# A change to a kernel

A Trainium2 kernel in raw Bass. Each change is traced through the code before it is run; then its result is given, and at the end why.

## The inputs

From the reference program:

~~~python
kernel_name = 'mk_conv_attn_hybrid_d4_conv_nchw512_r4_17e2eb'
~~~

The reference program's inputs, by name, type and shape:

~~~text
x: float32 [2, 128, 32, 32]
L0_conv_bn1_g: float32 [128]
L0_conv_bn1_b: float32 [128]
L0_conv_bn2_g: float32 [128]
L0_conv_bn2_b: float32 [128]
L0_conv_qw: float32 [8, 16, 16]
L0_conv_kw: float32 [8, 16, 16]
L0_conv_vw: float32 [8, 16, 16]
L0_conv_out_w: float32 [128, 128]
L0_conv_out_b: float32 [128]
L0_conv_off_dw_w: float32 [16, 1, 6, 6]
L0_conv_off_dw_b: float32 [16]
L0_conv_off_pw_w: float32 [2, 16]
L0_conv_cpb_w1: float32 [2, 32]
L0_conv_cpb_b1: float32 [32]
L0_conv_cpb_w2: float32 [32, 32]
L0_conv_cpb_b2: float32 [32]
L0_conv_cpb_w3: float32 [32, 1]
L0_conv_cpb_b3: float32 [1]
L0_conv_mlp_w1: float32 [512, 128]
L0_conv_mlp_b1: float32 [512]
L0_conv_mlp_w2: float32 [128, 512]
L0_conv_mlp_b2: float32 [128]
L1_conv_gn_w: float32 [128]
L1_conv_gn_b: float32 [128]
L1_conv_wq: float32 [128, 128]
L1_conv_bq: float32 [128]
L1_conv_wk: float32 [128, 128]
L1_conv_bk: float32 [128]
L1_conv_wv: float32 [128, 128]
L1_conv_bv: float32 [128]
L1_conv_wo: float32 [128, 128]
L1_conv_bo: float32 [128]
L2_attn_W_qkv: float32 [128, 384]
L2_attn_rel_table: float32 [257, 16]
L2_attn_W_out: float32 [128, 128]
L2_attn_b_out: float32 [128]
L2_ffn_W1: float32 [512, 128]
L2_ffn_b1: float32 [512]
L2_ffn_W2: float32 [512, 512]
L2_ffn_b2: float32 [512]
L2_ffn_W3: float32 [128, 512]
L2_ffn_b3: float32 [128]
L3_attn_Wq: float32 [64, 128]
L3_attn_Wk: float32 [64, 128]
L3_attn_Wv: float32 [128, 128]
L3_attn_Wg: float32 [128, 128]
L3_attn_Wgk1: float32 [16, 128]
L3_attn_Wgk2: float32 [64, 16]
L3_attn_bgk2: float32 [64]
L3_attn_g_norm_w: float32 [32]
L3_attn_Wo: float32 [128, 128]
L3_ffn_expert_sel: float32 [32, 128]
L3_ffn_keys: float32 [32, 128, 32]
L3_ffn_values: float32 [32, 32, 128]
~~~

## The kernel

This version passes the check below. Parts that the changes do not touch are left out, as marked.

~~~python
from contextlib import ExitStack
import numpy as np
import concourse.bass as bass
from concourse import mybir
F32 = mybir.dt.float32
I32 = mybir.dt.int32
ALU = mybir.AluOpType
ACT = mybir.ActivationFunctionType
AX = mybir.AxisListType
P = 128
NB = 2
PIX = 1024
T = NB * PIX
CH = 512
NCH = T // CH
BN_SCALE = float(1.0 / np.sqrt(np.float32(1.0 + 1e-5)))
class Stage:
# ... lines 18 to 20 left out
    def sb(self, name, shape, dt=F32):
        return self.ctx.enter_context(self.nc.sbuf_tensor(name, shape, dt))
    def sem(self, name):
        if name not in self.sems:
            self.sems[name] = self.nc.alloc_semaphore(name)
        return self.sems[name]
# ... lines 27 to 36 left out
        self.eng, self.sem, self.n = eng, sem, 0
# ... lines 38 to 41 left out
def bc(ap, axis, n):
    shape = list(ap.shape)
    ap = ap.unsqueeze(axis)
    shape.insert(axis, n)
    return ap.broadcast_to(shape)
class Pack:
    def __init__(self):
        self.parts, self.at, self.n = [], {}, 0
    def add(self, name, a):
        a = a.reshape(a.shape[0], -1)
        full = np.zeros((P, a.shape[1]), np.float32)
        full[: a.shape[0]] = a
        self.at[name] = (self.n, a.shape[0], a.shape[1])
        self.parts.append(full)
        self.n += a.shape[1]
    def array(self):
        return np.ascontiguousarray(np.concatenate(self.parts, axis=1))
# ... lines 59 to 71 left out
HID = 32
PAIRS = HEADS // 2
BATCHES = 8
HALF = PIX // 2
GCOLS = NB * HEADS * KEYS
def block_diag(w):
    g, o, i = w.shape
    full = np.zeros((g * i, g * o), w.dtype)
# ... lines 80 to 82 left out
def l0_pack(w):
    p = Pack()
    L = lambda n: w["L0_conv_" + n]
# ... lines 86 to 94 left out
    w1 = np.zeros((2, NB, PAIRS, 2, 2, 2, PAIRS, 2, 2, 2, HID), np.float32)
    for c in range(2):
        for q in range(PAIRS):
            for g in range(2):
                for half in range(2):
                    for low in range(2):
                        w1[c, :, q, g, half, low, q, low, g, half] = L("cpb_w1")[c]
    p.add("cpb_w1", w1.reshape(P, HEADS * P))
    p.add("cpb_w2", np.tile(L("cpb_w2"), (4, 1)))
    w3 = np.zeros((4, HID, BATCHES, HID), np.float32)
    for j in range(4):
        for n in range(BATCHES):
            w3[j, :, n, 4 * n + j] = L("cpb_w3")[:, 0]
    p.add("cpb_w3", w3.reshape(P, BATCHES * HID))
# ... lines 109 to 111 left out
    p.add("ident", np.eye(P, dtype=np.float32))
    p.add("quarter", np.repeat(np.concatenate([np.eye(4), -np.eye(4)[:, NB:]], axis=1).astype(np.float32), 32, axis=0))
    p.add("gmask", np.repeat(np.eye(HEADS, dtype=np.float32), DH, axis=0))
    ar = np.arange(KEYS)
    p.add("kgrid", np.tile(np.stack([ar % HK, ar // HK]).astype(np.float32).reshape(1, 2 * KEYS), (P, 1)))
    cq = (np.float32(2.0) * np.arange(HW, dtype=np.float32) / np.float32(HW - 1) - np.float32(1.0)).astype(np.float32)
    p.add("qgrid", np.tile(cq.reshape(1, HW), (P, 1)))
    rows = np.arange(P)
    p.add("minus_x", -(rows % HW + 0.5).astype(np.float32).reshape(P, 1))
    p.add("minus_y", np.stack([-(4 * c + rows // HW + 0.5) for c in range(8)], axis=1).astype(np.float32))
# ... lines 122 to 124 left out
    L = lambda n: w["L0_conv_" + n]
# ... lines 126 to 131 left out
def l0_prepare(nc, X, PS, W, loaded, KM, VT, Q, A, B, NF, SPARE, x_in):
    with ExitStack() as ctx:
        st = Stage(nc, ctx)
        sb, sem = st.sb, st.sem
        s1 = sb("l0_s1", [P, 1])
        part = lambda at, n: SPARE[:, at:at + n]
        XN = part(0, T)
# ... lines 139 to 156 left out
        F = XN.rearrange("p (r n) -> p r n", n=HALF)
# ... lines 158 to 163 left out
        def _(dve):
# ... lines 165 to 187 left out
            link(dve.tensor_tensor(offm[:], bc(off[:], 2, HEADS), bc(bc(W["gmask"], 1, NB), 3, KEYS), ALU.mult))
            dve.sem_inc(sem("offm"), 1)
            dve.wait_ge(sem("tanh"), 1)
            for c in range(2):
                grid = bc(W["kgrid"][:, c * KEYS:(c + 1) * KEYS], 1, NB * HEADS)
# ... lines 193 to 196 left out
            link(dve.tensor_tensor(sel, V.rearrange("p c g (t k) -> p (c g) k t", t=4),
                                   bc(W["ident"].rearrange("p (g t) -> p g t", t=4), 2, 16), ALU.mult))
            link(dve.tensor_reduce(own[:], sel.rearrange("p g k t -> p k g t"), AX.XY, ALU.add))
            link(dve.tensor_tensor(pos[:], bc(W["qgrid"], 1, 16), bc(own[:], 2, HW), ALU.subtract))
# ... lines 201 to 214 left out
            for b in range(NB):
                for c in range(2):
                    q = NB * c + b
                    dve.scalar_tensor_tensor(F[:, q], sgn[:], W["quarter"][:, q:q + 1], mag[:], ALU.mult,
# ... lines 219 to 226 left out
            for b in range(NB):
                dve.tensor_tensor(kvm[:, b], PS[:, 4 + b].rearrange("p (g k) -> p g k", g=HEADS),
                                  bc(W["gmask"], 2, KEYS), ALU.mult).then_inc(sem("kvm"), 1)
# ... lines 230 to 235 left out
            for b in range(NB):
                m = bc(W["gmask"], 2, KEYS)
                dve.tensor_tensor(vm[:, b], bc(PS[:, 7, b * KEYS:(b + 1) * KEYS], 1, HEADS), m,
                                  ALU.mult).then_inc(sem("vm"), 1)
                dve.scalar_tensor_tensor(KM[:, b], bc(PS[:, 6, b * KEYS:(b + 1) * KEYS], 1, HEADS), DH ** -0.5, m,
# ... lines 241 to 244 left out
        def _(act):
# ... lines 246 to 258 left out
            act.activation(off[:].rearrange("p b k -> p (b k)"), conv[:].rearrange("p b y x -> p (b y x)"), ACT.Gelu,
                           bias=W["off_dw_b"]).then_inc(sem("off"), 1)
            act.wait_ge(sem("shift"), 1)
            act.activation(V.rearrange("p c g k -> p (c g k)"), PS[:, 4:8].rearrange("p a n -> p (a n)"),
                           ACT.Tanh).then_inc(sem("tanh"), 1)
            act.wait_ge(sem("pixels"), 1)
            act.activation(hy[:, 0], PX[:, 0], ACT.Abs, bias=W["minus_x"]).then_inc(sem("ax"), 1)
            act.wait_ge(sem("ax"), 1)
            act.activation(hx[:], hy[:, 0], ACT.Relu, bias=1.0, scale=-1.0).then_inc(sem("hx"), 1)
            act.wait_ge(sem("hx"), 1)
            def hat(c):
                if c >= 2:
                    act.wait_ge(sem("wt"), c - 1)
                act.activation(hy[:, c % 2], PX[:, 1], ACT.Abs, bias=W["minus_y"][:, c:c + 1]).then_inc(sem("ay"), 1)
                act.wait_ge(sem("ay"), c + 1)
                act.activation(hy[:, c % 2], hy[:, c % 2], ACT.Relu, bias=1.0, scale=-1.0).then_inc(sem("hy"), 1)
            def a_out(n):
                act.wait_ge(sem("ab"), n + 1)
                act.activation(A[:, n // 2, (n % 2) * 16:(n % 2) * 16 + 16].rearrange("p u q -> p (u q)"),
                               PS[:, 2 * (n % 2)], ACT.Identity, bias=W["cpb_b1"]).then_inc(sem("a_out"), 1)
# ... lines 279 to 286 left out
            act.activation(mag[:], mag[:], ACT.Ln, bias=1.0).then_inc(sem("logs"), 1)
# ... lines 288 to 300 left out
        def _(pe):
# ... lines 302 to 304 left out
            for n in range(16):
                if n % 4 == 0:
                    pe.wait_ge(sem("q_flat"), n // 4 + 1)
                ins = pe.transpose(PS[:, n // 4, (n % 4) * P:(n % 4 + 1) * P], XN[:, n * P:(n + 1) * P], W["ident"])
# ... lines 309 to 324 left out
            def layer1(n):
# ... lines 326 to 329 left out
                for c in range(2):
                    if g == 0:
                        pe.wait_ge(sem("f"), NB * b + c + 1)
                    ins = pe.matmul(PS[:, 2 * (n % 2) + c], W["cpb_w1"][:, g * P:(g + 1) * P], F[:, NB * c + b],
# ... lines 334 to 347 left out
            for n in range(NB * PAIRS):
                ins = pe.transpose(PS[:, 4 + n // 4, (n % 4) * P:(n % 4 + 1) * P],
                                   vm[:, n // 4, 2 * (n % 4):2 * (n % 4) + 2].rearrange("p g k -> p (g k)"), W["ident"])
# ... lines 351 to 354 left out
def reg_wait(eng, sem, value, passed):
    eng.wait_ge(sem, value)
    eng.sem_inc(passed, 1)
def l0_scores(nc, PS, W, KM, Q, A, WORK, NF, SALL):
    with ExitStack() as ctx:
        st = Stage(nc, ctx)
        sb, sem = st.sb, st.sem
# ... lines 362 to 378 left out
        def _(pool):
            for c in range(CYCLES):
# ... lines 381 to 385 left out
                pool.tensor_tensor(image(H1R[:, c % 3]), bc(a, 2, 16), bc(b, 3, HW), ALU.add).then_inc(sem("added"), 1)
        @block.scalar
        def _(act):
            act.wait_ge(sem("negb2"), 1)
            act.wait_ge(sem("c"), 2)
            act.activation(NEGC[:, :, PAIRS:].rearrange("p j n i y -> p j (n i y)"), PS[:, 4:8], ACT.Identity,
                           bias=negb2[:], scale=-1.0).then_inc(sem("negc_act"), 1)
# ... lines 393 to 398 left out
            def relu2(c, part):
# ... lines 400 to 402 left out
                act.activation(H2R[:, (2 * c + part) % 3], PS[:, RELU:RELU + 2], ACT.Relu,
                               bias=W["cpb_b2"]).then_inc(sem("h2_relu"), 1)
# ... lines 405 to 413 left out
        def _(dve):
# ... lines 415 to 420 left out
            def max1(c):
# ... lines 422 to 429 left out
                dve.tensor_tensor(image(H1M[:, c % 2]), bc(b, 3, HW), bc(a, 2, 16), ALU.max).then_inc(sem("h1_max"), 1)
            def max2(c, part):
# ... lines 432 to 436 left out
                dve.tensor_tensor(image(H2M[:, (2 * c + part) % 3]), image(PS[:, MAX + j:MAX + j + 2]),
                                  bc(NEGC[:, j:j + 2, n, i, rows(half)], 3, HW), ALU.max).then_inc(sem("h2_max"), 1)
            def tile_out(h):
                dve.wait_ge(sem("l3_max"), 4 * (h + 1))
                n, half = divmod(h, 2)
                d = bc(D[:, n, rows(half)], 2, HW)
# ... lines 443 to 457 left out
        def _(pe):
            def w2(j):
                return W["cpb_w2"][32 * j:32 * j + 32]
            def offsets(b):
                for j in range(4):
                    for u in range(4):
                        ins = pe.matmul(PS[32 * u:32 * u + 32, 4 * b + j], w2(j),
                                        B[32 * j:32 * j + 32, 1, PAIRS * b:PAIRS * b + PAIRS, :, HW * u:HW * u + HW],
                                        start=True, stop=True, tile_position=(32 * j, 32 * u))
                ins.then_inc(sem("c"), 1)
            def constants():
                pe.wait_ge(sem("negc_dve"), 1)
                pe.wait_ge(sem("negc_act"), 1)
                for i in range(4):
                    for j in range(4):
                        ins = pe.matmul(PS[32 * j:32 * j + 32, ACC, 0:NB * PAIRS * HW],
                                        W["cpb_w3"][:, (2 * i + 1) * HID:(2 * i + 2) * HID], NEGC[:, j, :, i],
                                        start=(i == 0), stop=(i == 3), tile_position=(0, 32 * j), skip_group_check=True)
# ... lines 476 to 486 left out
            def layer2(j, bank, h):
                for u in range(4):
                    ins = pe.matmul(PS[32 * u:32 * u + 32, bank], w2(j), h[32 * j:32 * j + 32, u], start=True, stop=True,
                                    tile_position=(32 * j, 32 * u))
# ... lines 491 to 516 left out
            def layer3_relu(c):
# ... lines 518 to 521 left out
                for j in range(4):
                    ins = pe.matmul(PS[32 * j:32 * j + 32, ACC], W["cpb_w3"][:, 2 * i * HID:(2 * i + 1) * HID],
                                    H2R[:, (2 * c + j // 2) % 3, j % 2], start=False, stop=False,
                                    tile_position=(0, 32 * j), skip_group_check=True)
                ins.then_inc(sem("l3_relu"), 1)
            def layer3_max(c):
                i = c % 4
                pe.wait_ge(sem("h2_max"), 2 * (c + 1))
                for j in range(4):
                    ins = pe.matmul(PS[32 * j:32 * j + 32, ACC], W["cpb_w3"][:, (2 * i + 1) * HID:(2 * i + 2) * HID],
                                    H2M[:, (2 * c + 1 - j // 2) % 3, j % 2], start=False, stop=(i == 3),
                                    tile_position=(0, 32 * j), skip_group_check=True)
# ... lines 534 to 551 left out
def l0_attend(nc, X, PS, W, SALL, VT):
    with ExitStack() as ctx:
        st = Stage(nc, ctx)
        sb, sem = st.sb, st.sem
# ... lines 556 to 564 left out
        def _(pe):
            def turn(s):
                if s >= 2:
                    pe.wait_ge(sem("shifted"), s - 1)
                for t in range(4):
                    ins = pe.transpose(PS[:, s % 2, t * P:(t + 1) * P], SALL[:, s, t * P:(t + 1) * P], W["ident"])
                ins.then_inc(sem("turned"), 1)
            def back(s):
# ... lines 573 to 575 left out
                for t in range(4):
                    ins = pe.transpose(PS[:, 2 + s % 2, t * P:(t + 1) * P],
                                       E[:, s % 3, 2 * t:2 * t + 2].rearrange("p g k -> p (g k)"), W["ident"])
# ... lines 579 to 597 left out
        def _(dve):
            link = Chain(dve, sem("dve_chain"))
            def shift(s):
# ... lines 601 to 605 left out
                dve.tensor_tensor(E[:, s % 3], t, bc(mx[:], 2, KEYS), ALU.subtract).then_inc(sem("shifted"), 1)
# ... lines 607 to 623 left out
        def _(pool):
            for s in range(TILES):
                pool.wait_ge(sem("inverse"), s + 1)
                pool.tensor_tensor(E[:, s % 3], E[:, s % 3], bc(rden[:, s % 2], 2, KEYS), ALU.mult
# ... lines 628 to 643 left out
def l0_mlp(nc, X, PS, W):
    with ExitStack() as ctx:
        st = Stage(nc, ctx)
        sb, sem = st.sb, st.sem
        s2 = sb("ml_s2", [P, 1])
        XN = sb("ml_xn", [P, T])
# ... lines 650 to 686 left out
        def _(act):
            for g in range(4 * NCH):
# ... lines 689 to 692 left out
                act.activation(H[:, n % 2, k], PS[:, g % 6], ACT.Gelu, bias=W["mlp_b1"][:, k:k + 1]
                               ).then_inc(sem("gelu"), 1)
ITILES = PIX // P
def l1_pack(w):
    p = Pack()
    L = lambda n: w["L1_conv_" + n]
# ... lines 699 to 702 left out
    p.add("ident", np.eye(P, dtype=np.float32))
    p.add("group", np.kron(np.eye(32), np.full((4, 4), 0.25)).astype(np.float32))
    return p
def l1_attention(nc, X, PS, W):
    with ExitStack() as ctx:
        st = Stage(nc, ctx)
        sb, sem = st.sb, st.sem
# ... lines 710 to 794 left out
        def _(act):
            act.wait_ge(sem("inverse"), 1)
            act.activation(rstd[:], rstd[:], ACT.Sqrt).then_inc(sem("root"), 1)
            for n in range(NCH):
                act.wait_ge(sem("q"), n + 1)
                act.activation(Qm[:, n * CH:(n + 1) * CH], PS[:, n], ACT.Identity, bias=W["bq"]).then_inc(sem("q_out"), 1)
# ... lines 801 to 804 left out
            def exp(s):
# ... lines 806 to 809 left out
                act.activation(E[:, s % 2], v, ACT.Exp, bias=nmx[:, s % 2:s % 2 + 1], scale=SCALE,
# ... lines 811 to 817 left out
            def out(n):
                act.wait_ge(sem("o_turned"), n + 1)
                act.activation(AO[:, n * CH:(n + 1) * CH], PS[:, n], ACT.Identity,
                               bias=W["bv"]).then_inc(sem("ao"), 1)
# ... lines 822 to 829 left out
        def _(pe):
# ... lines 831 to 856 left out
            def back(s):
                pe.wait_ge(sem("exp"), s + 1)
                for h in range(2):
                    if s >= 1:
                        pe.wait_ge(sem("pt_dve" if h else "pt_act"), s)
                    for j in range(4):
                        t = 4 * h + j
                        ins = pe.transpose(PS[:, 4 + h, j * P:(j + 1) * P], E[:, s % 2, t * P:(t + 1) * P], W["ident"])
# ... lines 865 to 882 left out
            for n in range(NCH):
                pe.wait_ge(sem("o"), 4 * n + 4)
                for j in range(4):
                    ins = pe.transpose(PS[:, n, j * P:(j + 1) * P], O[:, 4 * n + j], W["ident"])
# ... lines 887 to 890 left out
def layer_norm(nc, name, X, XN, PS, centre, mean, eps):
    with ExitStack() as ctx:
        st = Stage(nc, ctx)
        sb, sem = st.sb, st.sem
# ... lines 895 to 913 left out
        def _(act):
# ... lines 915 to 919 left out
            for n in range(NCH):
                act.wait_ge(sem("var"), n + 1)
                act.activation(R[:, n * CH:(n + 1) * CH], PS[:, 4 + n], ACT.Ln, bias=eps).then_inc(sem("log"), 1)
# ... lines 923 to 930 left out
def l2a_pack(w):
    p = Pack()
    L = lambda n: w["L2_attn_" + n]
# ... lines 934 to 938 left out
    p.add("ident", np.eye(P, dtype=np.float32))
    p.add("mean", np.full((P, P), 1.0 / P, np.float32))
    p.add("centre", np.eye(P, dtype=np.float32) - np.float32(1.0 / P))
    p.add("eps", np.full((P, 1), 1e-5, np.float32))
    hm = np.zeros((P, HEADS + 1), np.float32)
    hm[:, :HEADS] = np.repeat(np.eye(HEADS, dtype=np.float32), DH, axis=0)
    p.add("hmask", hm)
    p.add("pick", np.tile(np.eye(HID, DH, dtype=np.float32), (4, 1)))
# ... lines 947 to 950 left out
        sb, sem = st.sb, st.sem
# ... lines 952 to 974 left out
    sem = st.sem
# ... lines 976 to 1008 left out
def l2_heads(nc, st, block, PS, W, scratch, Qm, K, V, VH, qh, qd, RD, band, raw, mx, den, rden, E, PT, OG, O, SCALE):
    sem = st.sem
# ... lines 1011 to 1016 left out
    def heads(eng, lag, emit):
        for s in range(lag):
            emit(0, s, 2)
        with eng.Fori(0, HEADS - 2) as n:
# ... lines 1021 to 1037 left out
    def _(pe):
# ... lines 1039 to 1058 left out
        def back(i, b, t):
            pe.wait_ge(sem("exp"), tiles(i, t) + 1 + EXP)
            for h in range(2):
                pe.wait_ge(sem("pt_dve" if h else "pt_act"), tiles(i, t) + PTS)
                for j in range(4):
                    c = (4 * h + j) * P
                    ins = pe.transpose(PS[:, 4 + h, j * P:(j + 1) * P], E[:, t % 2, c:c + P], W["ident"])
                ins.then_inc(sem("backs"), 1)
        def values(i, b, t):
# ... lines 1068 to 1072 left out
            for j in range(ITILES):
                r = 32 * (j % 4)
                ins = pe.matmul(PS[r:r + 32, 7], VH[:, b, j], PT[:, t // GT, j].rearrange("p t i -> p (t i)"),
                                start=(j < 4), stop=(j >= 4), tile_position=(0, r), skip_group_check=True)
# ... lines 1077 to 1107 left out
    def _(act):
# ... lines 1109 to 1116 left out
        def exp(i, b, t):
            act.wait_ge(sem("top"), tiles(i, t) + 1)
            act.wait_ge(sem("backs"), tiles(i, t) * 2 - 2 + BACK)
            act.activation(E[:, t % 2], wide(t), ACT.Exp, bias=mx[:, t % 2:t % 2 + 1], scale=SCALE,
# ... lines 1121 to 1146 left out
    def _(dve):
# ... lines 1148 to 1167 left out
        def outputs(n, i, b, t):
# ... lines 1169 to 1173 left out
            dve.tensor_tensor(O[:, b * ITILES + t + 1 - GT:b * ITILES + t + 1, bass.ds(n * DH, DH)],
                              PS[:, 7, 0:GT * DH].rearrange("p (t d) -> p t d", d=DH), bc(rden[:, b, g], 2, DH),
# ... lines 1176 to 1192 left out
    def _(pool):
        def repeat_ends(f, b):
            reg_wait(pool, sem("rd"), tiles(f, ITILES) + RDS, sem("pool_passed"))
# ... lines 1196 to 1204 left out
        def head_values(n, b):
            reg_wait(pool, sem("valued"), groups(n * NB + b - 1, 0) + VALUED, sem("pool_passed"))
# ... lines 1207 to 1210 left out
        with pool.Fori(0, HEADS - 1) as n:
            for b in range(NB):
# ... lines 1213 to 1215 left out
                repeat_ends(i + 2, b)
                reg_wait(pool, sem("added"), tiles(i, ITILES) + ADDED, sem("pool_passed"))
                head_queries(qh, "qh", i + 2, n + 1, b)
        for b in range(NB):
            head_values(HEADS - 1, b)
    @block.sync
    def _(sp):
        sp.sem_inc(sem("rd_sent"), SENT)
        def skew(f, b, name):
            sp.wait_ge(sem(name), f * 2 + 2)
            sp.dma_start(scratch[b], RD[:, b]).then_inc(sem("rd_sent"), 16)
            sp.wait_ge(sem("rd_sent"), (f + 1) * 16 + SENT)
            sp.wait_ge(sem("added"), tiles(f, 0) - ITILES + ADDED)
            rows = bass.AP(tensor=scratch.tensor, offset=b * P * ITILES * ROW + LEFT,
                           ap=[[ITILES * ROW - 1, P], [ROW, ITILES], [1, WIN]])
            sp.dma_start(band[:, b], rows).then_inc(sem("band_in"), 16)
        for f in range(NB):
            skew(f, f, "first_ends")
        with sp.Fori(0, HEADS - 1) as n:
            for b in range(NB):
                skew(n * 2 + b + 2, b, "ends")
        sp.wait_ge(sem("band_in"), HEADS * NB * 16)
def l2_output(nc, st, X, PS, W, O, AO):
    sem = st.sem
    with nc.Block() as block:
        @block.tensor
        def _(pe):
            for n in range(NCH):
                for j in range(4):
                    ins = pe.transpose(PS[:, n, j * P:(j + 1) * P], O[:, 4 * n + j], W["ident"])
                ins.then_inc(sem("o_turned"), 1)
            for n in range(NCH):
                pe.wait_ge(sem("ao"), n + 1)
                pe.matmul(PS[:, 4 + n], W["w_out"], AO[:, n * CH:(n + 1) * CH], start=True, stop=True).then_inc(sem("out"), 1)
        @block.scalar
        def _(act):
            for n in range(NCH):
                act.wait_ge(sem("o_turned"), n + 1)
                act.activation(AO[:, n * CH:(n + 1) * CH], PS[:, n], ACT.Copy).then_inc(sem("ao"), 1)
        @block.vector
        def _(dve):
            for n in range(NCH):
                dve.wait_ge(sem("out"), n + 1)
                x = X[:, n * CH:(n + 1) * CH]
                dve.scalar_tensor_tensor(x, PS[:, 4 + n], W["b_out"], x, ALU.add, ALU.add)
HB = 4
NODES = 32
GUESSES = 8
STEPS_N = PIX - 1
DT = 1.0 / (PIX - 1)
CLOSE = 2.0 ** -18
def integration(nodes, times):
    x = np.cos(np.pi * (np.arange(nodes) + 0.5) / nodes)
    k = np.arange(nodes)
    to_coef = 2.0 / nodes * np.cos(np.outer(k, np.arccos(x)))
    to_coef[0] *= 0.5
    t = lambda z: np.cos(np.outer(np.arange(nodes + 2), np.arccos(np.clip(z, -1.0, 1.0))))
    z = 2.0 * times - 1.0
    tz, t0 = t(z), t(np.array([-1.0]))
    anti = np.zeros((nodes, len(times)))
    for n in range(nodes):
        if n == 0:
            a = lambda v: v[1]
        elif n == 1:
            a = lambda v: v[2] / 4.0
        else:
            a = lambda v, n=n: v[n + 1] / (2.0 * (n + 1)) - v[n - 1] / (2.0 * (n - 1))
        anti[n] = a(tz) - a(t0)
    return (0.5 * to_coef.T @ anti).astype(np.float32)
def l2f_pack(w):
    p = Pack()
    L = lambda n: w["L2_ffn_" + n]
    p.add("w1", L("W1").T)
    p.add("w2", L("W2").T.reshape(HB, P, HB * P).transpose(1, 0, 2))
    p.add("w3", L("W3").T.reshape(HB, P, P).transpose(1, 0, 2))
    p.add("b1", L("b1").reshape(HB, P).T)
    p.add("b2", L("b2").reshape(HB, P).T)
    p.add("b3", L("b3").reshape(P, 1))
    p.add("b3_row", np.tile(L("b3").reshape(1, P), (NB * NODES, 1)))
    p.add("mean", np.full((P, P), 1.0 / P, np.float32))
# ... lines 1296 to 1362 stand in the diff
        sb, sem = st.sb, st.sem
        Z = sb("s_z", [P, 2, CH])
        KS = sb("s_k", [P, 2, CH])
        S = sb("s_sum", [P, T])
        H1 = sb("s_h1", [P, 2, HB, CH])
        H2 = sb("s_h2", [P, 2, HB, CH])
        NEW = sb("s_new", [P, T])
        ones = sb("s_ones", [P, PIX])
        gap = sb("s_gap", [P, 2])
        size = sb("s_size", [P, 2])
        off = sb("s_off", [P, 2])
        flag = sb("s_flag", [1, 1], I32)
        EV = 4
        GROUPS = EV * 2 * (2 * HB + 1)
        block = ctx.enter_context(nc.Block())
        def schedule():
            out = []
            for e in range(EV):
                for layer in range(3):
                    for c in range(2):
                        for k in range(HB if layer < 2 else 1):
                            out.append((e, layer, c, k))
            return out
        GR = schedule()
        acts = [g for g, x in enumerate(GR) if x[1] < 2]
        dves = [g for g, x in enumerate(GR) if x[1] == 2]
        NA, ND = len(acts), len(dves)
        @block.tensor
        def _(pe):
            end = pe.alloc_register("pe_end")
            pe.reg_mov(end, STEPS_N)
            with pe.Fori(0, end) as sweep:
                with pe.Fori(0, NB) as b:
                    it = sweep * 2 + b
                    for g, (e, layer, c, k) in enumerate(GR):
                        if g >= 8:
                            before = g - 8
                            if before in acts:
                                pe.wait_ge(sem("tanh"), it * NA + acts.index(before) + 1)
                            else:
                                pe.wait_ge(sem("taken"), it * ND + dves.index(before) + 1)
                        elif g == 0:
                            pe.wait_ge(sem("free"), it + 1)
                        bank = PS[:, g % 8]
                        if layer == 0:
                            if e == 0:
                                if c == 0 and k == 0:
                                    pe.wait_ge(sem("y"), sweep + 1)
                                x = Y[:, bass.ds(b * PIX + c * CH, CH)]
                            else:
                                if k == 0:
                                    pe.wait_ge(sem("z"), (it * (EV - 1) + e - 1) * 2 + c + 1)
                                x = Z[:, c]
                            pe.matmul(bank, W["w1"][:, k * P:(k + 1) * P], x, start=True, stop=True).then_inc(sem("filled"), 1)
                        elif layer == 1:
                            if k == 0:
                                pe.wait_ge(sem("tanh"), it * NA + (e * 2 * 2 + c) * HB + HB)
                            for m in range(HB):
                                col = (m * HB + k) * P
                                ins = pe.matmul(bank, W["w2"][:, col:col + P], H1[:, c, m], start=(m == 0), stop=(m == HB - 1))
                            ins.then_inc(sem("filled"), 1)
                        else:
                            pe.wait_ge(sem("tanh"), it * NA + ((e * 2 + 1) * 2 + c) * HB + HB)
                            for m in range(HB):
                                ins = pe.matmul(bank, W["w3"][:, m * P:(m + 1) * P], H2[:, c, m], start=(m == 0),
                                                stop=(m == HB - 1))
                            ins.then_inc(sem("filled"), 1)
                reg_wait(pe, sem("off"), sweep + 1, sem("pe_passed"))
                pe.matmul(PS[0:1, 0, 0:1], off[:, 0:1], ones[:, 0:1], start=True, stop=False)
                pe.matmul(PS[0:1, 0, 0:1], off[:, 1:2], ones[:, 0:1], start=False, stop=True).then_inc(sem("count"), 1)
                reg_wait(pe, sem("flag"), sweep + 1, sem("pe_passed"))
                pe.reg_load(end, flag[0:1, 0:1])
        @block.scalar
        def _(act):
            end = act.alloc_register("act_end")
            act.reg_mov(end, STEPS_N)
            with act.Fori(0, end) as sweep:
                with act.Fori(0, NB) as b:
                    it = sweep * 2 + b
                    for g in acts:
                        e, layer, c, k = GR[g]
                        act.wait_ge(sem("filled"), it * GROUPS + g + 1)
                        H = H1 if layer == 0 else H2
                        bias = W["b1" if layer == 0 else "b2"][:, k:k + 1]
                        act.activation(H[:, c, k], PS[:, g % 8], ACT.Tanh, bias=bias).then_inc(sem("tanh"), 1)
                reg_wait(act, sem("flag"), sweep + 1, sem("act_passed"))
                act.reg_load(end, flag[0:1, 0:1])
        @block.vector
        def _(dve):
            end = dve.alloc_register("dve_end")
            dve.reg_mov(end, STEPS_N)
            dve.memset(ones[:], 1.0)
            dve.sem_inc(sem("y"), 1)
            dve.sem_inc(sem("free"), 1)
            with dve.Fori(0, end) as sweep:
                for b in range(NB):
                    it = sweep * 2 + b
                    for d, g in enumerate(dves):
# ... lines 1461 to 1463 left out
                        y = Y[:, bass.ds(b * PIX + c * CH, CH)]
                        if e < EV - 1:
                            dve.tensor_scalar(KS[:, c], PS[:, g % 8], W["b3"], None, ALU.add).then_inc(sem("k"), 1)
                            dve.wait_ge(sem("k"), (it * (EV - 1) + e) * 2 + c + 1)
                            dve.scalar_tensor_tensor(Z[:, c], KS[:, c], DT / 2.0 if e < 2 else DT, y, ALU.mult,
# ... lines 1469 to 1474 left out
                        else:
                            dve.scalar_tensor_tensor(s, PS[:, g % 8], W["b3"], s, ALU.add, ALU.add).then_inc(sem("taken"), 1)
# ... lines 1477 to 1479 left out
                    steps, new = S[:, c:c + PIX], NEW[:, c:c + PIX]
                    dve.tensor_scalar(steps, steps, DT / 6.0, None, ALU.mult).then_inc(sem("scaled"), 1)
                    dve.tensor_copy(NEW[:, c:c + 1], Y0[:, b:b + 1])
                    dve.wait_ge(sem("scaled"), it + 1)
                    dve.tensor_tensor_scan(NEW[:, c + 1:c + PIX], ones[:, 0:PIX - 1], S[:, c:c + PIX - 1],
                                           Y0[:, b:b + 1], ALU.mult, ALU.add).then_inc(sem("new"), 1)
                    dve.wait_ge(sem("new"), it + 1)
                    dve.tensor_tensor(steps, new, Y[:, c:c + PIX], ALU.subtract).then_inc(sem("moved"), 1)
                    dve.wait_ge(sem("moved"), it + 1)
                    dve.tensor_reduce(gap[:, b:b + 1], steps, AX.X, ALU.max, apply_absolute_value=True)
# ... lines 1490 to 1495 left out
                dve.tensor_copy(Y[:], NEW[:]).then_inc(sem("y"), 1)
# ... lines 1497 to 1499 left out
                reg_wait(dve, sem("flag"), sweep + 1, sem("dve_passed"))
                dve.reg_load(end, flag[0:1, 0:1])
def first_token_norm(nc, X, PS, W, Y0):
    with ExitStack() as ctx:
        st = Stage(nc, ctx)
        sb, sem = st.sb, st.sem
# ... lines 1506 to 1515 left out
        def _(act):
            act.wait_ge(sem("var"), 1)
            act.activation(R[:], PS[:, 1, 0:NB], ACT.Sqrt, bias=W["eps"]).then_inc(sem("root"), 1)
        @block.vector
        def _(dve):
# ... lines 1521 to 1526 left out
            dve.tensor_tensor(Y0[:], C[:], R[:], ALU.mult)
def l2_trajectory(nc, X, PS, W):
    with ExitStack() as ctx:
        Y0 = ctx.enter_context(nc.sbuf_tensor("t_y0", [P, NB], F32))
        Y = ctx.enter_context(nc.sbuf_tensor("t_y", [P, T], F32))
        first_token_norm(nc, X, PS, W, Y0)
        l2_guess(nc, PS, W, Y0, Y)
        l2_sweeps(nc, PS, W, Y0, Y)
        with nc.Block() as block:
            @block.vector
            def _(dve):
                dve.tensor_tensor(X[:], X[:], Y[:], ALU.add)
# ... lines 1539 to 1545 left out
def l3a_pack(w):
    p = Pack()
    L = lambda n: w["L3_attn_" + n]
# ... lines 1549 to 1557 left out
    p.add("ident", np.eye(P, dtype=np.float32))
    p.add("mean", np.full((P, P), 1.0 / P, np.float32))
    p.add("centre", np.eye(P, dtype=np.float32) - np.float32(1.0 / P))
    p.add("eps", np.full((P, 1), 1e-5, np.float32))
    p.add("head_mean", np.kron(np.eye(GH), np.full((GV, GV), 1.0 / GV)).astype(np.float32))
    p.add("hmask", np.kron(np.eye(NB * GH), np.ones((GK, 1))).astype(np.float32))
    p.add("cmask", np.kron(np.eye(CPT), np.ones((GC, 1))).astype(np.float32))
    p.add("causal", np.kron(np.eye(CPT), np.triu(np.ones((GC, GC)))).astype(np.float32))
    return p
def l3_gates(nc, PS, W, XN, QE, KE, KD, V, QM, decay):
    with ExitStack() as ctx:
        st = Stage(nc, ctx)
        sb, sem = st.sb, st.sem
# ... lines 1571 to 1607 left out
        def _(act):
# ... lines 1609 to 1613 left out
            link(act.activation(z[:], PS[:, 4:6].rearrange("p a n -> p (a n)"), ACT.Identity, bias=W["bgk2"]))
# ... lines 1615 to 1617 left out
            act.activation(mag[:], mag[:], ACT.Ln, bias=1.0).then_inc(sem("log"), 1)
# ... lines 1619 to 1631 left out
        def _(pool):
            pool.memset(keep[:], 1.0).then_inc(sem("ones"), 1)
            pool.wait_ge(sem("ones"), 1)
# ... lines 1635 to 1668 left out
def l3_chunks(nc, PS, W, KE, KD, V, QM, decay, OT):
    with ExitStack() as ctx:
        st = Stage(nc, ctx)
        sb, sem = st.sb, st.sem
        KDM = sb("gb_kdm", [P, 2, CPT, P])
        S = sb("gb_s", [P, PIX // GC + 1, P])
# ... lines 1675 to 1677 left out
        def _(dve):
            dve.memset(S[:, 0], 0.0).then_inc(sem("state"), 1)
            def keys(t):
# ... lines 1681 to 1683 left out
                dve.tensor_tensor(KDM[:, t % 2], bc(PS[:, t % 2, 0:P], 1, CPT), bc(W["cmask"], 2, P),
# ... lines 1685 to 1693 left out
            def masked(t):
                for b in range(NB):
# ... lines 1696 to 1698 left out
                    dve.tensor_tensor(AM[:, t % 2, b], PS[:, 4 + b].rearrange("p (h c) -> p h c", h=GH), bc(W["causal"], 1, GH),
# ... lines 1700 to 1715 left out
        def _(pe):
            def turn(t):
                if t >= 2:
                    pe.wait_ge(sem("kdm"), t - 1)
                pe.transpose(PS[:, t % 2, 0:P], KD[:, t * P:(t + 1) * P], W["ident"]).then_inc(sem("turned"), 1)
# ... lines 1721 to 1762 left out
def l3_gated_output(nc, X, PS, W, XN, OT):
    with ExitStack() as ctx:
        st = Stage(nc, ctx)
        sb, sem = st.sb, st.sem
        SQ = sb("go_sq", [P, 2, CH])
        R = sb("go_r", [P, T])
        G = sb("go_g", [P, T])
# ... lines 1770 to 1782 left out
        def _(act):
# ... lines 1784 to 1787 left out
            for n in range(NCH):
                act.wait_ge(sem("g"), n + 1)
                act.activation(G[:, col(n)], PS[:, n], ACT.Silu).then_inc(sem("silu"), 1)
            for n in range(NCH):
                act.wait_ge(sem("ms"), n + 1)
                act.activation(R[:, col(n)], PS[:, 4 + n], ACT.Ln, bias=W["eps"]).then_inc(sem("log"), 1)
# ... lines 1794 to 1797 left out
        def _(dve):
            for n in range(NCH):
                dve.wait_ge(sem("silu"), n + 1)
                dve.scalar_tensor_tensor(G[:, col(n)], G[:, col(n)], W["g_norm"], OT[:, col(n)], ALU.mult,
# ... lines 1802 to 1804 left out
                dve.tensor_tensor(OT[:, col(n)], G[:, col(n)], R[:, col(n)], ALU.mult).then_inc(sem("gated"), 1)
# ... lines 1806 to 1810 left out
        sb = lambda name, shape: ctx.enter_context(nc.sbuf_tensor(name, shape, F32))
# ... lines 1812 to 1827 left out
def l3f_pack(w):
    p = Pack()
    L = lambda n: w["L3_ffn_" + n]
# ... lines 1831 to 1833 left out
    p.add("ident", np.eye(P, dtype=np.float32))
    p.add("mean", np.full((P, P), 1.0 / P, np.float32))
    p.add("centre", np.eye(P, dtype=np.float32) - np.float32(1.0 / P))
    p.add("eps", np.full((P, 1), 1e-5, np.float32))
    p.add("index", np.tile(np.arange(EXPERTS, dtype=np.float32), (P, 1)))
    return p
def l3_experts(nc, X, XN, PS, W):
    with ExitStack() as ctx:
        st = Stage(nc, ctx)
        sb, sem = st.sb, st.sem
# ... lines 1844 to 1853 left out
        def _(pe):
# ... lines 1855 to 1858 left out
            def hidden(t):
# ... lines 1860 to 1864 left out
                ins.then_inc(sem("hidden"), 1)
            def turn(t):
                pe.wait_ge(sem("weighted"), 2 * (t + 1))
                for k in range(2):
                    if t >= 1:
                        pe.wait_ge(sem("ht"), 2 * (t - 1) + k + 1)
                    for j in range(4):
                        ins = pe.transpose(PS[:, 4 + k, j * P:(j + 1) * P],
                                           H[:, t % 2, 4 * (4 * k + j):4 * (4 * k + j) + 4].rearrange("p e h -> p (e h)"),
                                           W["ident"])
# ... lines 1875 to 1885 left out
            for t in range(TT + 1):
                if t < TT:
                    hidden(t)
# ... lines 1889 to 1906 left out
        def _(dve):
# ... lines 1908 to 1916 left out
            index = bc(W["index"], 1, TT)
# ... lines 1918 to 1925 left out
            for t in range(TT):
                dve.wait_ge(sem("hidden"), t + 1)
                if t >= 2:
                    dve.wait_ge(sem("turned"), 2 * (t - 1))
                for k in range(2):
                    e = slice(16 * k, 16 * k + 16)
                    dve.scalar_tensor_tensor(H[:, t % 2, e], PS[:, 2 * (t % 2) + k].rearrange("p (e h) -> p e h", h=EH),
                                             0.0, bc(GW[:, t, e], 2, EH), ALU.max, ALU.mult).then_inc(sem("weighted"), 1)
# ... lines 1934 to 1937 left out
def build(nc, x_dram, packs, offsets, out_dram):
    with ExitStack() as ctx:
        sb = lambda name, shape: ctx.enter_context(nc.sbuf_tensor(name, shape, F32))
        sem = lambda name: ctx.enter_context(nc.semaphore(name))
        X = sb("residual", [P, T])
        PS = ctx.enter_context(nc.psum_tensor("banks", [P, 8, CH], F32))
# ... lines 1944 to 2003 left out
        XN = sb("normed", [P, T])
        scratch = nc.dram_tensor("distances", (NB, P, ITILES, ROW), F32, kind="Internal").ap()
        W = ready("l2a", stay["l2a"])
        layer_norm(nc, "l2a_norm", X, XN, PS, W["centre"], W["mean"], W["eps"])
        l2_attention(nc, X, XN, PS, W, scratch)
        W = ready("l2f", stay["l2f"])
        l2_trajectory(nc, X, PS, W)
        send({"l3f": stay["l2f"]})
        W = ready("l3a", shared)
        layer_norm(nc, "l3a_norm", X, XN, PS, W["centre"], W["mean"], W["eps"])
        l3_attention(nc, X, XN, PS, W)
        W = ready("l3f", stay["l2f"])
# ... lines 2016 to 2033 left out
~~~

## The check

Each version is built for the chip and then run in the instruction-level simulator with its race detector on. The run must end, and the outputs must be finite and agree with the reference within bounds. A version can fail by a data race, a semaphore race, a deadlock, NaN or inf, wrong values, a read of memory that it has not written, or a refusal by the build. The simulator fills memory that was never written with NaN and refuses most reads of bytes that still belong to an earlier tile.

## Change 1, to the kernel above

~~~diff
--- before.py
+++ after.py
@@ -1296,67 +1296,105 @@
     p.add("centre", np.eye(P, dtype=np.float32) - np.float32(1.0 / P))
     p.add("eps", np.full((P, 1), 1e-5, np.float32))
     x = 0.5 + 0.5 * np.cos(np.pi * (np.arange(NODES) + 0.5) / NODES)
-    p.add("to_nodes", np.kron(np.eye(NB, dtype=np.float32), integration(NODES, x)))
-    p.add("to_steps", np.kron(np.eye(NB, dtype=np.float32), integration(NODES, np.arange(PIX) * DT)))
+    nodes, row = np.kron(np.eye(NB, dtype=np.float32), integration(NODES, x)), np.zeros((32, 1), np.float32)
+    row[0] = 1.0
+    p.add("to_nodes", np.concatenate([nodes, row * np.ones((1, NB * NODES), np.float32)]))
+    steps = np.tile(integration(NODES, np.arange(PIX) * DT), (NB, 1))
+    b2 = np.zeros((32, PIX), np.float32)
+    b2[0, :HB * P] = L("b2")
+    p.add("to_steps", np.concatenate([steps, b2]))
+    p.add("node_times", np.tile(np.tile(x, NB).astype(np.float32), (P, 1)))
+    p.add("ident", np.eye(NB * NODES, dtype=np.float32))
     return p
 def l2_guess(nc, PS, W, Y0, Y):
     with ExitStack() as ctx:
         st = Stage(nc, ctx)
         sb, sem = st.sb, st.sem
         N = NB * NODES
+        HALF_H = HB * P // 2
         YN = sb("g_y", [P, N])
+        BASE = sb("g_base", [P, N])
         H1 = sb("g_h1", [P, HB, N])
-        H2 = sb("g_h2", [P, HB, N])
+        H2 = sb("g_h2", [N, HB * P])
+        G = sb("g_g", [P, HB, N])
         F = sb("g_f", [N, P])
+        MOVED, STEPS, FIRST = 5, (0, 1, 2, 6), (6, 7, 0, 5)
+        both = lambda v: v.rearrange("p (b n) -> p b n", b=NB)
         block = ctx.enter_context(nc.Block())
         @block.vector
         def _(dve):
-            dve.tensor_copy(YN[:].rearrange("p (b n) -> p b n", b=NB), bc(Y0[:], 2, NODES)).then_inc(sem("y"), 1)
-            with dve.Fori(0, GUESSES) as g:
-                dve.wait_ge(sem("f"), g + 1)
-                dve.tensor_tensor(F[:], PS[0:N, 2, 0:P], W["b3_row"], ALU.add).then_inc(sem("f_out"), 1)
+            dve.tensor_copy(both(YN[:]), bc(Y0[:], 2, NODES)).then_inc(sem("y"), 1)
+            dve.scalar_tensor_tensor(both(BASE[:]), both(W["node_times"]), W["b3"], bc(Y0[:], 2, NODES), ALU.mult, ALU.add
+                                     ).then_inc(sem("base"), 1)
+            dve.wait_ge(sem("base"), 1)
+            for g in range(GUESSES):
+                for h in range(2):
+                    dve.wait_ge(sem("g"), 2 * g + h + 1)
+                    dve.tensor_copy(G[:, 2 * h:2 * h + 2].rearrange("p m n -> p (m n)"), PS[:, 3 + h, 0:2 * N]
+                                    ).then_inc(sem("g_out"), 1)
                 dve.wait_ge(sem("moved"), g + 1)
-                dve.tensor_tensor(YN[:].rearrange("p (b n) -> p b n", b=NB),
-                                  PS[:, 3, 0:N].rearrange("p (b n) -> p b n", b=NB), bc(Y0[:], 2, NODES),
-                                  ALU.add).then_inc(sem("y"), 1)
-            for n in range(NCH):
+                if g < GUESSES - 1:
+                    dve.tensor_tensor(YN[:], PS[:, MOVED, 0:N], BASE[:], ALU.add).then_inc(sem("y"), 1)
+                else:
+                    dve.tensor_tensor(F[:], PS[0:N, MOVED, 0:P], W["b3_row"], ALU.add).then_inc(sem("f"), 1)
+            for n in range(0, NCH, 2):
                 dve.wait_ge(sem("steps"), n + 1)
-                dve.tensor_scalar(Y[:, n * CH:(n + 1) * CH], PS[:, 4 + n], Y0[:, n // 2:n // 2 + 1], None, ALU.add)
+                dve.tensor_scalar(Y[:, n * CH:(n + 1) * CH], PS[:, STEPS[n]], Y0[:, n // 2:n // 2 + 1], None, ALU.add)
         @block.scalar
         def _(act):
-            with act.Fori(0, GUESSES) as g:
+            for g in range(GUESSES):
                 for k in range(HB):
-                    act.wait_ge(sem("z1"), g + 1)
-                    act.activation(H1[:, k], PS[:, 0, k * N:(k + 1) * N], ACT.Tanh, bias=W["b1"][:, k:k + 1]
+                    act.wait_ge(sem("z1"), g * HB + k + 1)
+                    act.activation(H1[:, k], PS[:, FIRST[k], 0:N], ACT.Tanh, bias=W["b1"][:, k:k + 1]
                                    ).then_inc(sem("h1"), 1)
-                for k in range(HB):
-                    act.wait_ge(sem("z2"), g + 1)
-                    act.activation(H2[:, k], PS[:, 1, k * N:(k + 1) * N], ACT.Tanh, bias=W["b2"][:, k:k + 1]
+                for h in range(2):
+                    act.wait_ge(sem("z2"), 2 * g + h + 1)
+                    act.activation(H2[:, h * HALF_H:(h + 1) * HALF_H], PS[0:N, 1 + h, 0:HALF_H], ACT.Tanh
                                    ).then_inc(sem("h2"), 1)
+            for n in range(1, NCH, 2):
+                act.wait_ge(sem("steps"), n + 1)
+                act.activation(Y[:, n * CH:(n + 1) * CH], PS[:, STEPS[n]], ACT.Identity, bias=Y0[:, n // 2:n // 2 + 1])
         @block.tensor
         def _(pe):
-            with pe.Fori(0, GUESSES) as g:
+            for g in range(GUESSES):
                 pe.wait_ge(sem("y"), g + 1)
                 for k in range(HB):
-                    ins = pe.matmul(PS[:, 0, k * N:(k + 1) * N], W["w1"][:, k * P:(k + 1) * P], YN[:], start=True, stop=True)
-                ins.then_inc(sem("z1"), 1)
-                pe.wait_ge(sem("h1"), g * HB + HB)
-                for k in range(HB):
+                    pe.matmul(PS[:, FIRST[k], 0:N], W["w1"][:, k * P:(k + 1) * P], YN[:], start=True,
+                              stop=True).then_inc(sem("z1"), 1)
+                for h in range(2):
+                    pe.matmul(PS[0:N, 1 + h, 0:HALF_H], W["to_nodes"][N:N + 32], W["to_steps"][N:N + 32, h * HALF_H:(h + 1) * HALF_H],
+                              start=True, stop=False, tile_position=(N, 0))
+                for h in range(2):
                     for m in range(HB):
-                        c = (m * HB + k) * P
-                        ins = pe.matmul(PS[:, 1, k * N:(k + 1) * N], W["w2"][:, c:c + P], H1[:, m], start=(m == 0),
+                        if h == 0:
+                            pe.wait_ge(sem("h1"), g * HB + m + 1)
+                        c = m * HB * P + h * HALF_H
+                        ins = pe.matmul(PS[0:N, 1 + h, 0:HALF_H], H1[:, m], W["w2"][:, c:c + HALF_H], start=False,
                                         stop=(m == HB - 1))
-                ins.then_inc(sem("z2"), 1)
-                pe.wait_ge(sem("h2"), g * HB + HB)
+                    ins.then_inc(sem("z2"), 1)
+                last = g == GUESSES - 1
+                for h in range(2):
+                    pe.wait_ge(sem("h2"), 2 * g + h + 1)
+                    for m in (2 * h, 2 * h + 1):
+                        out, hidden = PS[:, 3 + h, m % 2 * N:m % 2 * N + N], H2[:, m * P:(m + 1) * P]
+                        if last:
+                            ins = pe.transpose(out, hidden, W["ident"])
+                        else:
+                            ins = pe.matmul(out, hidden, W["to_nodes"][0:N], start=True, stop=True)
+                    ins.then_inc(sem("g"), 1)
                 for m in range(HB):
-                    ins = pe.matmul(PS[0:N, 2, 0:P], H2[:, m], W["w3"][:, m * P:(m + 1) * P], start=(m == 0),
-                                    stop=(m == HB - 1))
-                ins.then_inc(sem("f"), 1)
-                reg_wait(pe, sem("f_out"), g + 1, sem("pe_passed"))
-                pe.matmul(PS[:, 3, 0:N], F[:], W["to_nodes"], start=True, stop=True).then_inc(sem("moved"), 1)
-            for n in range(NCH):
-                pe.matmul(PS[:, 4 + n], F[:], W["to_steps"][:, n * CH:(n + 1) * CH], start=True,
-                          stop=True).then_inc(sem("steps"), 1)
+                    pe.wait_ge(sem("g_out"), 2 * g + m // 2 + 1)
+                    w3 = W["w3"][:, m * P:(m + 1) * P]
+                    if last:
+                        ins = pe.matmul(PS[0:N, MOVED, 0:P], G[:, m], w3, start=(m == 0), stop=(m == HB - 1))
+                    else:
+                        ins = pe.matmul(PS[:, MOVED, 0:N], w3, G[:, m], start=(m == 0), stop=(m == HB - 1))
+                ins.then_inc(sem("moved"), 1)
+            pe.wait_ge(sem("f"), 1)
+            for n in range(NCH):
+                r, c = n // 2 * NODES, n % 2 * CH
+                pe.matmul(PS[:, STEPS[n]], F[r:r + NODES], W["to_steps"][r:r + NODES, c:c + CH], start=True, stop=True,
+                          tile_position=(r, 0)).then_inc(sem("steps"), 1)
 def l2_sweeps(nc, PS, W, Y0, Y):
     with ExitStack() as ctx:
         st = Stage(nc, ctx)
~~~

### Trace

1. Hunk by hunk. `l2f_pack`: `to_nodes` grows from 64 to 96 rows, `to_steps` goes from [64, 2048] to [96, 1024], and `node_times` [128, 64] and `ident` [64, 64] are new. Buffers: `BASE` and `G` are new, and `H2` becomes [64, 512]. Vector block: the `Fori` is unrolled, `G` copies read banks 3 and 4, `YN` or `F` is made from bank 5, and the even steps are evacuated. Scalar block: tanh reads banks 6, 7, 0, 5, then 1 and 2, and the odd steps are written to `Y`. Tensor block: `z1` per k, bias matmuls into banks 1 and 2, node integration or transpose into banks 3 and 4, `w3` into bank 5, and steps into banks 0, 1, 2, 6. Semaphores: `base`, `g`, `g_out` are new, `f` changes role, `f_out` and `pe_passed` go.

2. Pack shapes. N = 64. `nodes` is [64, 64] and `row * np.ones((1, 64))` is [32, 64] with ones in its first row only, giving 96 rows. `steps` is a [32, 1024] matrix tiled twice, so [64, 1024]. `b2[0, :512]` takes 512 values, and `L("b2").reshape(HB, P)` shows 512 exist. `Pack.add` pads to 128 rows and records 96. `b3_row` is used against the 64-row `F[:]`, so the view has the recorded rows and `[N:N + 32]` is rows 64 to 95, inside it. Columns: the pack loses 1024 and gains 128, 3584 bytes less per partition. `BASE`, `G` and the larger `H2` add 256 + 1024 + 1024 bytes. The lines that size the pack's buffer are left out.

3. Algebra of a normal guess. `H1[:, m]` is [128, 64], and the moving operand `W["w2"][:, c:c + HALF_H]` with `c = m * 512 + h * 256` covers input block m and outputs 256h to 256h+255. The result is nodes by hidden units, so a bias varies along the free axis. The bias matmul supplies it: row 64 of `to_nodes` (ones) times row 64 of `to_steps` (b2). Rows 65 to 95 are zero in both, not unwritten. Next, `H2[:, m*P:(m+1)*P]` [64, 128] against `to_nodes[0:64]` gives [128, 64], and `w3` [128, 128] against `G[:, m]` gives [128, 64] in bank 5. Adding `BASE` = time·b3 + Y0 replaces the integral of b3: the integration of a constant yields 0.5·(z + 1) = t. `np.tile(x, NB)` matches the (b n) order. The result equals the old iteration.

4. Last guess, g = 7. `pe.transpose(out, hidden, W["ident"])`: [64, 128] with a 64×64 identity gives [128, 64], in fp32. Then `G[:, m]` is stationary with `w3` moving, giving [64, 128] in `PS[0:64, 5, 0:128]`; `b3_row` is added and `F` is [64, 128]. Steps: n = 0 uses r = 0, c = 0; n = 1 uses r = 0, c = 512; n = 2 uses r = 32, c = 0; n = 3 uses r = 32, c = 512. Output column n·512 is b·1024 + c with b = n // 2, and the added `Y0[:, n // 2]` agrees.

5. Is the bias matmul legal and does its sum survive? K = 32 at partition 64 for both operands, output from partition 0, `tile_position=(64, 0)`: the row matches where the operands start and the column where the output starts, as the Trainium skill's TensorE page requires. `start=True` clears bits in bank 1 (then bank 2) over quadrants 0 and 1, as the Trainium skill's PSUM page states for the written quadrants. The later matmuls write the same 64 partitions and 256 columns with `start=False`, so they add. No other start touches bank 1 or 2 before `z2`: `FIRST` banks 6, 7, 0, 5 were issued earlier. The two open groups lie in two banks.

6. Do different row tiles collide? The bias tiles share row 64 and use banks 1 and 2. The matmuls that follow use all 128 rows, row group 64 included, so they are not a disjoint row tile running beside it. In the steps, row tile 0 writes banks 0 and 1 and row tile 32 writes banks 2 and 6. Within the steps no bank is shared between the two row tiles, so the row-tile collision has no pair there.

7. Counts, first trip. PE waits `y` ≥ 1 and the first copy gives it. `z1` reaches 1 to 4; ACT waits k + 1 and `h1` reaches 4. PE waits `h1` m + 1 for h = 0; h = 1 needs no new wait since `h1` was already 4. `z2` reaches 1, 2; ACT gives `h2` 1, 2; PE waits these and gives `g` 1, 2; DVE gives `g_out` 1, 2; PE waits 1, 1, 2, 2 for m = 0 to 3 and gives `moved` 1; DVE gives `y` 2. Middle, g = 3: `y` ≥ 4, `z1` 13 to 16, `h2` 7 and 8, `g_out` 7 and 8, `moved` 4. Last, g = 7: `y` ≥ 8, and the supply is 1 + 7 = 8. `f` is 1 and PE waits 1. `steps` 1 to 4: DVE waits 1 and 3, ACT waits 2 and 4. No cycle, and each semaphore has one incrementing engine.

8. PSUM reuse. Bank 5 serves both as `FIRST[3]` and `MOVED`. Could the `w3` write come before ACT reads k = 3? PE has waited `h1` ≥ 4g + 4, so no. Could `z1` k = 3 of g + 1 overwrite bank 5 before DVE reads it? `y` ≥ g + 2 is attached to that DVE read. Banks 6, 7, 0 are released by the same `h1` wait, banks 1 and 2 by `h2` ≥ 2g + 2, and banks 3 and 4 by `g_out` ≥ 2g + 2. While ACT reads one `FIRST` bank PE writes another; while ACT reads bank 1 PE writes bank 2; while DVE reads bank 3 PE writes bank 4. The steps' banks 0, 1, 2, 6 were last read by ACT before `h1` 32 and `h2` 16, both waited for.

9. SBUF reuse. `YN` is rewritten after `moved`, which PE raises behind all `z1` matmuls; matmuls complete in program order. `H1[:, k]` of g + 1 waits `z1` of g + 1, issued behind the last `w2` matmul. `H2` half h waits `z2` of g + 1, behind the matmuls that read it. `G` of g + 1 is written after DVE waited `moved` ≥ g + 1. `BASE` is read by DVE itself, and `dve.wait_ge(sem("base"), 1)` covers that same-engine hazard.

10. Operands. Each DVE instruction has at most one PSUM tensor; `node_times` and the broadcast Y0 are both [128, 2, 32]. ACT writes `H2` on 64 partitions with no bias, as the L0 tanh does. `Y` now has a second writer, ACT, whose last activations carry no increment. Does the next stage see them? `l2_sweeps` has PE wait only on `y`, raised by DVE. The ACT block lies inside `nc.Block()`, closed when the `ExitStack` ends. The printed `l2_output` ends on an unsignalled DVE write of X, read by other engines in a later block, so the passing stages depend on the block end to order completed work. The code of that end is not shown; the dependence is on the same boundary.

11. Weighing. No wait lacks its increment, no bank is reused early, and the algebra matches. The riskiest new access is bank 5 shared by layer-one output k = 3 and `MOVED`, closed by `pe.wait_ge(sem("h1"), g * HB + m + 1)` one way and by the `y` wait the other. Remaining doubt lies in the builder's view of the [32, 64] tile at (64, 0) and ACT's final writes at the block end. The forecast is a pass.

Verdict before the run: it passes the check (chance of passing: 87 in 100).

### Result

The version passed the check. It also gave the right result on a Trainium2 chip.

## Why change 1 passed

A near version failed with a data race:

~~~text
PsumBankConflict: PSUM bank conflict (core 0): Activation READ(banks) and the earlier PE WRITE(banks) both use PSUM bank 6, partitions 0-31, and nothing orders them: the earlier instruction is PE instruction #5260 and engine Activation is only synchronized with PE instructions through #5259.
Prior Instruction I-10174 :  PE Matmult out=[dt.float32@banks_set+3136:[[4096, 128], [1, 64]]] in=[dt.float32@g_y_set:[[64, 128], [1, 64]], dt.float32@pack_l2f_l3f_set+128:[[4682, 128], [1, 128]]] start_tensor_calc=True stop_tensor_calc=True tile_size=(128, 128) tile_position=(0, 0)  update:S[z1]++1
[cut]
~~~

From that version to this one:

~~~diff
--- before.py
+++ after.py
@@ -1319,5 +1319,5 @@
         G = sb("g_g", [P, HB, N])
         F = sb("g_f", [N, P])
-        MOVED, STEPS = 5, (0, 1, 2, 6)
+        MOVED, STEPS, FIRST = 5, (0, 1, 2, 6), (6, 7, 0, 5)
         both = lambda v: v.rearrange("p (b n) -> p b n", b=NB)
         block = ctx.enter_context(nc.Block())
@@ -1346,5 +1346,5 @@
                 for k in range(HB):
                     act.wait_ge(sem("z1"), g * HB + k + 1)
-                    act.activation(H1[:, k], PS[:, 6 + k // 2, k % 2 * N:k % 2 * N + N], ACT.Tanh, bias=W["b1"][:, k:k + 1]
+                    act.activation(H1[:, k], PS[:, FIRST[k], 0:N], ACT.Tanh, bias=W["b1"][:, k:k + 1]
                                    ).then_inc(sem("h1"), 1)
                 for h in range(2):
@@ -1360,5 +1360,5 @@
                 pe.wait_ge(sem("y"), g + 1)
                 for k in range(HB):
-                    pe.matmul(PS[:, 6 + k // 2, k % 2 * N:k % 2 * N + N], W["w1"][:, k * P:(k + 1) * P], YN[:], start=True,
+                    pe.matmul(PS[:, FIRST[k], 0:N], W["w1"][:, k * P:(k + 1) * P], YN[:], start=True,
                               stop=True).then_inc(sem("z1"), 1)
                 for h in range(2):
~~~

The easiest place to break is the per-slice release of layer one. PE issues four `w1` matmuls, each ending in `.then_inc(sem("z1"), 1)`, and ACT starts on slice k at `act.wait_ge(sem("z1"), g * HB + k + 1)`. So ACT may read slice k while PE writes slice k + 1.

`FIRST` = `(6, 7, 0, 5)` with `PS[:, FIRST[k], 0:N]` gives each slice its own bank, so that overlap never meets in one bank. Bank 5 also serves `MOVED`: `pe.wait_ge(sem("h1"), g * HB + m + 1)`, reaching 4g + 4, guards the `w3` write, and the wait on `y` guards the return.

The near version used bank `6 + k // 2`, putting slices 0 and 1 in bank 6. The named write at offset 3136 = 6·512 + 64 is slice 1. ACT is synchronized only through #5259, one instruction earlier; the ACT read is likely slice 0. The columns are disjoint, yet the message calls it a bank conflict.

The deciding rule is in the message and in the Trainium skill's PSUM page: two engines may not touch one bank and quadrant at once, whatever the columns. The near version on a chip: not run.

The trace in hindsight. The forecast was right. Step 8 decided it: "While ACT reads one `FIRST` bank PE writes another", together with both directions of the bank 5 reuse.

Step 10 is false in "has PE wait only on `y`": before its first read of `Y`, PE also waits on `free`, and both are raised by DVE. Its doubt is unaffected.

Step 10 rested on the unshown end of the block for ACT's unsignalled writes to `Y`. The simulator pass and the right chip result settle that doubt for this program, as they do step 11's about the tile at (64, 0). The recounted sums of step 2 and counts of step 7 hold.

To carry over. When one wait for a group of matmuls is split into a wait per slice, check that slices still being written share no PSUM bank and quadrant with the slice another engine already reads; disjoint columns do not help.
